# A change to a kernel

A Trainium2 kernel in Tile for eight cores. Each change is traced through the code before it is run; then its result is given, and at the end why.

## The inputs

From the reference program:

~~~python
kernel_name = 'mk_seq_preln_d1_jaxref_r4_24bb2b'
~~~

The reference program's inputs, by name, type and shape, before any split over the cores:

~~~text
L0_attn_x: bfloat16 [2, 2048, 256]
L0_attn_Wq: bfloat16 [256, 256]
L0_attn_Wk: bfloat16 [64, 256]
L0_attn_Wv: bfloat16 [64, 256]
L0_attn_Wg: bfloat16 [64, 256]
L0_attn_Wo: bfloat16 [256, 256]
L0_attn_q_gain: bfloat16 [16]
L0_attn_lambda_param: bfloat16 [16]
L0_ffn_gate_w: bfloat16 [16, 256]
L0_ffn_gate_b: bfloat16 [16]
L0_ffn_We1: bfloat16 [16, 256, 128]
L0_ffn_be1: bfloat16 [16, 128]
L0_ffn_We2: bfloat16 [16, 128, 256]
L0_ffn_be2: bfloat16 [16, 256]
L0_ffn_We3: bfloat16 [16, 256, 128]
L0_ffn_be3: bfloat16 [16, 128]
L0_ffn_ws1: bfloat16 [256, 256]
L0_ffn_bs1: bfloat16 [256]
L0_ffn_ws2: bfloat16 [256, 256]
L0_ffn_bs2: bfloat16 [256]
L0_ffn_ws3: bfloat16 [256, 256]
L0_ffn_bs3: bfloat16 [256]
~~~

## The kernel

This version passes the check below. Parts that the changes do not touch are left out, as marked.

~~~python
import math
import ml_dtypes
import numpy as np
import concourse.bass as bass
from concourse import mybir
from concourse.kernels.custom_comms.mesh import (
    tile_mesh_allgather_device,
    tile_mesh_alltoall_device,
)
F = mybir.dt.float32
B = mybir.dt.bfloat16
AF = mybir.ActivationFunctionType
ALU = mybir.AluOpType
AX = mybir.AxisListType
RG = [list(range(8))]
S = 2048
D = 256
NT = S // 128
NE = 16
EPS_F = 1.1920928955078125e-07
def input_shard_spec():
    heads = ("core_a", "core_b")
    return {
        "L0_attn_x": ("hbm", None, None),
        "L0_attn_Wq": (heads, None),
        "L0_attn_Wk": (heads, None),
        "L0_attn_Wv": (heads, None),
        "L0_attn_Wg": (heads, None),
        "L0_attn_q_gain": (heads,),
        "L0_attn_lambda_param": (heads,),
    }
# ... lines 32 to 43 left out
    ident = np.eye(128, dtype=np.float32)
    cmask = np.where(k[:, None] <= k[None, :], np.float32(3e38), np.float32(0))
# ... lines 46 to 53 left out
    km = np.zeros((128, 2), np.float32)
    for p in range(128):
        q = p % 32
        km[p, 0] = 1.0 if (q < 8 or q == 16) else 0.0
        km[p, 1] = 1.0 if (8 <= q < 16 or q == 17) else 0.0
    return dict(sel=sel.astype(bf), rot=np.ascontiguousarray(rot), cst=cst, iblk=iblk.astype(bf), km=km)
def kernel(tc, ins, outs):
    nc = tc.nc
    out = outs[0]
    T = {k: nc.inline_tensor(v, name="tbl_" + k) for k, v in _tables().items()}
    x = ins["L0_attn_x"]
    I32 = mybir.dt.int32
    SC = 1.0 / math.sqrt(8.0)
    ISSUE = object()
    def rsqrt(pool, xin, shape, nm):
        y = pool.tile(shape, F, name=nm + "y")
        a = pool.tile(shape, F, name=nm + "a")
        nc.vector.tensor_scalar(a[:].bitcast(I32), xin[:].bitcast(I32), 1, None, op0=ALU.logical_shift_right)
        nc.vector.tensor_scalar(y[:].bitcast(I32), a[:].bitcast(I32), -1.0, float(0x5F3759DF), op0=ALU.mult, op1=ALU.add)
        for _ in range(2):
            nc.vector.tensor_tensor(a[:], y[:], y[:], op=ALU.mult)
            nc.vector.scalar_tensor_tensor(a[:], a[:], -0.5, xin[:], op0=ALU.mult, op1=ALU.mult)
            nc.vector.scalar_tensor_tensor(y[:], a[:], 1.5, y[:], op0=ALU.add, op1=ALU.mult)
        return y
    with (
# ... lines 79 to 83 left out
        tc.tile_pool(name="dram", bufs=1, space=bass.MemoryType.DRAM) as dp,
    ):
        pvbank = ps_m.tile([128, 512], F, name="pvbank")
        mbank = ps_m.tile([128, 512], F, name="mbank")
        turn = {"now": 0}
        def behind(inst, prev):
            if prev is not None:
                tc.add_manual_dep(
                    inst.ins,
                    prev.ins.name,
                    mybir.DependencyInfo(mybir.DependencyClass.NoSync, mybir.DependencyReason.DATA),
                    reason="issue order",
                )
        marks = {}
        def stile(name):
            return ps_s.tile([128, 1024], F, name=name, tag="s")
        class Part:
            def __init__(self, lo, count):
                self.lo, self.count = lo, count
            def f(self, a=0, b=None):
                hi = self.lo + (self.count if b is None else b)
                return mbank[:, 128 * (self.lo + a) : 128 * hi]
            def b(self, a=0, b=None):
                return self.f(a, b).bitcast(B)
        class Filler:
            def __init__(self, gen):
                self.gen, self.open, self.dead = gen, False, False
                self.go(None)
            def go(self, part):
                try:
                    v = self.gen.send(part)
                except StopIteration:
                    self.dead, self.open = True, False
                    return
                self.open = v is None
                if v is not None:
                    self.lo, self.hi, self.wait, self.rank = v
        wall = cp.tile([112, D], B, name="wall")
        xt = [cp.tile([128, 4, D], B, name=f"x{g}") for g in range(4)]
        nc.sync.dma_start(out=xt[0][:, 0:2, :], in_=x[0, 0:256, :].rearrange("(t p) d -> p t d", p=128))
        gl = cp.tile([128, 24], B, name="gl")
        nc.scalar.dma_start(out=gl[:, 0:4], in_=ins["L0_attn_q_gain"][:].partition_broadcast(128))
        nc.scalar.dma_start(out=wall[64:80, :], in_=ins["L0_attn_Wk"][:, :])
        nc.sync.dma_start(out=wall[0:64, :], in_=ins["L0_attn_Wq"][:, :])
        nc.scalar.dma_start(out=wall[80:96, :], in_=ins["L0_attn_Wv"][:, :])
        nc.sync.dma_start(out=wall[96:112, :], in_=ins["L0_attn_Wg"][:, :])
        warm = cp.tile([1, 2], F, name="warm")
        nc.vector.memset(warm[:], 1.0)
        nc.scalar.activation(warm[:, 1:2], warm[:, 0:1], AF.Sqrt)
        cst = cp.tile([128, 256], B, name="cst")
        ident = cst[:, 0:128]
        cmask = cst[:, 128:256]
        nc.gpsimd.memset(ident, 0.0)
        nc.gpsimd.affine_select(out=ident, in_=ident, compare_op=ALU.not_equal, fill=1.0, base=0, pattern=[[-1, 128]], channel_multiplier=1)
        nc.gpsimd.memset(cmask, 3e38)
        nc.gpsimd.affine_select(out=cmask, in_=cmask, compare_op=ALU.is_ge, fill=0.0, base=0, pattern=[[1, 128]], channel_multiplier=-1)
        rot = cp.tile([128, NT, 2, 16], F, name="rot")
        nc.gpsimd.dma_start(out=rot[:], in_=T["rot"][:, :, :, :])
        nc.sync.dma_start(out=xt[0][:, 2:4, :], in_=x[0, 256:512, :].rearrange("(t p) d -> p t d", p=128))
        nc.sync.dma_start(out=gl[:, 4:8], in_=ins["L0_attn_lambda_param"][:].partition_broadcast(128))
        km = cp.tile([128, 2], F, name="km")
        nc.sync.dma_start(out=km[:], in_=T["km"][:, :])
        for g in range(1, 4):
            nc.sync.dma_start(out=xt[g][:], in_=x[0, 512 * g : 512 * g + 512, :].rearrange("(t p) d -> p t d", p=128))
# ... lines 148 to 150 left out
        for g in range(4):
            t = cp.tile([128, 4, 128], B, name=f"yst{g}")
# ... lines 153 to 157 left out
        we1 = cp.tile([128, 18, 2, 128], B, name="we1")
        we3 = cp.tile([128, 18, 2, 128], B, name="we3")
        we2 = cp.tile([128, 18, D], B, name="we2")
        lr1 = cp.tile([128, 18, 128], B, name="lr1")
        lr3 = cp.tile([128, 18, 128], B, name="lr3")
        won = cp.tile([128, 2, D], B, name="won")
        nc.sync.dma_start(out=won[:], in_=ins["L0_attn_Wo"][:, :].rearrange("(c n) k -> n c k", c=2))
        woi = cp.tile([128, 4, D], B, name="woi")
        nc.sync.dma_start(out=woi[64:128, :, :], in_=T["iblk"][:, :, :])
        gwn = cp.tile([16, D], B, name="gwn")
# ... lines 168 to 176 left out
        sel = cp.tile([16, 16, 128], B, name="sel")
        nc.sync.dma_start(out=sel[:], in_=T["sel"][:, :, :])
        be2 = cp.tile([17, D], B, name="be2")
        nc.sync.dma_start(out=be2[0:16, :], in_=ins["L0_ffn_be2"][:, :])
        nc.sync.dma_start(out=be2[16:17, :], in_=ins["L0_ffn_bs2"][:].rearrange("(o d) -> o d", o=1))
        nc.sync.dma_start(out=gl[:, 8:24], in_=ins["L0_ffn_gate_b"][:].partition_broadcast(128))
        wT = cp.tile([128, 2, 112], B, name="wT")
        def proj_weights():
            pw = stile("pw")[:, 0:256].bitcast(B)
            for c in range(2):
                nc.tensor.transpose(pw[:, 128 * c : 128 * c + 112], wall[:, 128 * c : 128 * c + 128], ident[0:112, 0:112])
            nc.vector.tensor_copy(wT[:], pw[:, 0:256].rearrange("p (c o) -> p c o", c=2)[:, :, 0:112])
        gain5 = cp.tile([128, 5], F, name="gain5")
        nc.vector.memset(gain5[:], 1.0)
        nc.vector.tensor_copy(gain5[:, 0:4], gl[:, 0:4])
        lam8 = cp.tile([128, 8], F, name="lam8")
        nc.vector.memset(lam8[:], 1.0)
        nc.vector.tensor_copy(lam8[:, 4:8], gl[:, 4:8])
        QT, KA, KB, V = [], [], [], []
        qtoks, ktoks = [], []
        negmax = cp.tile([128, NT, 4, 2], B, name="negmax")
        nc.gpsimd.memset(negmax[:], 0.0)
        for g in range(4):
            qtoks.append(cp.tile([128, 4, 128], B, name=f"qtok{g}"))
            ktoks.append(cp.tile([128, 4, 128], B, name=f"ktok{g}"))
            V.append(cp.tile([128, 4, 2, 9], B, name=f"v{g}"))
            QT.append(cp.tile([128, 512], B, name=f"QT{g}"))
            KA.append(cp.tile([128, 512], B, name=f"KA{g}"))
            KB.append(cp.tile([128, 512], B, name=f"KB{g}"))
        def clear_tokens():
            for g in range(4):
                qtok, ktok, vt = qtoks[g], ktoks[g], V[g]
                nc.gpsimd.memset(qtok[:], 0.0)
                nc.gpsimd.memset(ktok[:], 0.0)
                nc.gpsimd.memset(ktok[:].rearrange("p t (h r) -> p t h r", h=4)[:, :, :, 16:18], 1.0)
                nc.gpsimd.tensor_copy(qtok[:].rearrange("p t (h r) -> p t h r", h=4)[:, :, :, 16:18], negmax[:, 4 * g : 4 * g + 4])
                nc.gpsimd.memset(vt[:, :, :, 8:9], 1.0)
        def prologue(g, t0, nt, first, qk_only=None, act=False, lag=2):
            xg = xt[g]
            tp = cp if first else wp
            qtok, ktok = qk_only or (qtoks[g], ktoks[g])
            nm = f"{g}_{t0}"
            fs = "_f" if first else ""
            xT = tp.tile([128, 2, 4, 128], B, name=f"xT{fs}")
            qk = tp.tile([128, 4, 112], F, name=f"qk{fs}")
            sq = tp.tile([128, 4, 80], F, name=f"sq{fs}")
            st = tp.tile([128, 4, 6], F, name=f"st{fs}")
            mv = tp.tile([128, 4, 2], F, name=f"mv{fs}")
            us = range(0, nt, 2)
            xc = tp.tile([128, 4, D], B, name=f"xc{fs}")
            for t in range(nt):
                bn = nc.vector.bn_stats(st[:, t, :], xg[:, t0 + t, :])
                if not first and not qk_only and not act:
                    behind(bn, marks.get("kb"))
            for t in range(nt):
                nc.vector.bn_aggr(mv[:, t, :], st[:, t, :])
                nc.vector.tensor_scalar(xc[:, t, :], xg[:, t0 + t, :], mv[:, t, 0:1], None, op0=ALU.subtract)
            q = yield 2 * len(us), 2 * len(us), 0, 1
            pxs = []
            for u in us:
                px = stile(f"px{nm}")[:, 0:256].bitcast(B) if first else q.b(u, u + 2)
                for i in range(2):
                    for c in range(2):
                        o = (c * 2 + i) * 128
                        nc.tensor.transpose(px[:, o : o + 128], xc[:, u + i, 128 * c : 128 * c + 128], ident)
                pxs.append(px)
            yield None
            for u, px in zip(us, pxs):
                nc.vector.tensor_copy(xT[:, :, u : u + 2, :], px.rearrange("p (c t n) -> p c t n", c=2, t=2))
            q = yield 2 * len(us), 2 * len(us), 0, 1
            pqs = []
            for u in us:
                pq = stile(f"pq{nm}")[:, 0:256] if first else q.f(u, u + 2)
                pqv = pq[:, 0:224].rearrange("p (t o) -> p t o", t=2)
                for i in range(2):
                    for c in range(2):
                        nc.tensor.matmul(pqv[:, i, :], xT[:, c, u + i, :], wT[:, c, :], start=(c == 0), stop=(c == 1))
                pqs.append(pqv)
            yield None
            for u, pqv in zip(us, pqs):
                if act:
                    nc.scalar.activation(sq[:, u : u + 2, :], pqv[:, :, 0:80], AF.Square)
                    nc.scalar.copy(qk[:, u : u + 2, :], pqv)
                else:
                    nc.vector.tensor_copy(qk[:, u : u + 2, :], pqv)
            if not act:
                (nc.vector if qk_only else nc.gpsimd).tensor_tensor(sq[:, 0:nt, :], qk[:, 0:nt, 0:80], qk[:, 0:nt, 0:80], op=ALU.mult)
            qa = tp.tile([128, 4, 5, 16], F, name=f"qa{fs}")
            qb = tp.tile([128, 4, 5, 16], F, name=f"qb{fs}")
            qv = qk[:, 0:nt, 0:80].rearrange("p t (h r) -> p t h r", h=5)
            rt = rot[:, 4 * g + t0 : 4 * g + t0 + nt, :, :]
            cs = rt[:, :, 0, :].unsqueeze(2).broadcast_to([128, nt, 5, 16])
            sn = rt[:, :, 1, :].unsqueeze(2)
            vr = tp.tile([128, nt, 6], F, name=f"vr{nt}{fs}")
            ss = tp.tile([128, nt, 5], F, name=f"ss{nt}{fs}")
            nc.vector.tensor_scalar(vr[:, :, 5:6], mv[:, 0:nt, 1:2], 1e-5, None, op0=ALU.add)
            nc.vector.tensor_reduce(ss[:], sq[:, 0:nt, :].rearrange("p t (h r) -> p t h r", h=5), axis=AX.X, op=ALU.add)
            nc.vector.scalar_tensor_tensor(vr[:, :, 0:5], vr[:, :, 5:6].broadcast_to([128, nt, 5]), 16 * EPS_F, ss[:], op0=ALU.mult, op1=ALU.add)
            re = nc.vector if first or qk_only else nc.gpsimd
            if first:
                sr = tp.tile([128, nt, 6], F, name=f"sr{nt}{fs}")
                nc.scalar.activation(sr[:], vr[:], AF.Sqrt)
            re.tensor_tensor(qa[:, 0:nt], qv, cs, op=ALU.mult)
            re.tensor_tensor(qb[:, 0:nt, :, 0:8], qv[:, :, :, 8:16], sn[:, :, :, 0:8].broadcast_to([128, nt, 5, 8]), op=ALU.mult)
            re.tensor_tensor(qb[:, 0:nt, :, 8:16], qv[:, :, :, 0:8], sn[:, :, :, 8:16].broadcast_to([128, nt, 5, 8]), op=ALU.mult)
            re.tensor_tensor(qa[:, 0:nt], qa[:, 0:nt], qb[:, 0:nt], op=ALU.add)
            if first:
                rr = tp.tile([128, nt, 6], F, name=f"rs{nt}{fs}")
                nc.vector.reciprocal(rr[:], sr[:])
            else:
                rr = rsqrt(tp, vr, [128, nt, 6], f"rr{nt}")
            rg = tp.tile([128, nt, 5], F, name=f"rg{nt}{fs}")
            nc.vector.scalar_tensor_tensor(rg[:], rr[:, :, 0:5], 4.0, gain5[:].unsqueeze(1).broadcast_to([128, nt, 5]), op0=ALU.mult, op1=ALU.mult)
            qd = qtok[:, t0 : t0 + nt, :].rearrange("p t (h r) -> p t h r", h=4)[:, :, :, 0:16]
            kd = ktok[:, t0 : t0 + nt, :].rearrange("p t (h r) -> p t h r", h=4)[:, :, :, 0:16]
            nc.vector.tensor_tensor(qd, qa[:, 0:nt, 0:4, :], rg[:, :, 0:4].unsqueeze(3).broadcast_to([128, nt, 4, 16]), op=ALU.mult)
            nc.vector.tensor_tensor(
                kd, qa[:, 0:nt, 4:5, :].broadcast_to([128, nt, 4, 16]), rg[:, :, 4:5].unsqueeze(3).broadcast_to([128, nt, 4, 16]), op=ALU.mult
            )
            if not qk_only:
                vg = tp.tile([128, nt, 32], F, name=f"vg{nt}{fs}")
                nc.vector.tensor_tensor(vg[:], qk[:, 0:nt, 80:112], rr[:, :, 5:6].broadcast_to([128, nt, 32]), op=ALU.mult)
            q = yield 2 * len(us), 2 * len(us), 0 if act else lag, 1
            pks = []
            for u in us:
                pk = stile(f"pk{nm}")[:, 0:256].bitcast(B) if first else q.b(u, u + 2)
                for i in range(2):
                    nc.tensor.transpose(pk[:, 128 * i : 128 * i + 128], qtok[:, t0 + u + i, :], ident)
                    nc.tensor.transpose(pk[:, 256 + 128 * i : 384 + 128 * i], ktok[:, t0 + u + i, :], ident)
                pks.append(pk)
            yield None
            for u, pk in zip(us, pks):
                o = 128 * (t0 + u)
                nc.vector.tensor_copy(QT[g][:, o : o + 256], pk[:, 0:256])
                nc.vector.tensor_scalar(KA[g][:, o : o + 256], pk[:, 256:512], km[:, 0:1], None, op0=ALU.mult)
                marks["kb"] = nc.vector.tensor_scalar(KB[g][:, o : o + 256], pk[:, 256:512], km[:, 1:2], None, op0=ALU.mult)
            if qk_only:
                return
            eg = tp.tile([128, nt, 16], F, name=f"eg{nt}{fs}")
            nc.scalar.activation(eg[:], vg[:, :, 16:32], AF.Tanh, scale=0.5)
            for c in range(2):
                nc.vector.scalar_tensor_tensor(
                    V[g][:, t0 : t0 + nt, c, 0:8], eg[:, :, 8 * c : 8 * c + 8], 1.0, vg[:, :, 8 * c : 8 * c + 8], op0=ALU.add, op1=ALU.mult
                )
        def row_maxima():
            mask = cp.tile([128, 128], F, name="rmask")
            pt = stile("rmt")[:, 0:64].bitcast(B)
            nc.tensor.transpose(pt, cmask, ident)
            nc.vector.tensor_scalar(mask[:], pt, 1.0, 2e38, op0=ALU.min, op1=ALU.mult)
            nc.vector.tensor_scalar(mask[:], mask[:], -1e38, None, op0=ALU.add)
            toks = (qtoks[3], ktoks[3])
            for tk in toks:
                nc.vector.memset(tk[:], 0.0)
            proj_weights()
            for g in range(4):
                f = Filler(prologue(g, 0, 4, False, toks))
                while not f.dead:
                    f.go(None if f.open else Part(0, 4))
            for i in range(NT):
                g, nb = i // 4, i // 4 + 1
                pm = wp.tile([128, 8, 5], F, name="rpm")
                nc.vector.memset(pm[:], -3e38)
                for h in range(4):
                    for c in range(2):
                        for b in range(nb):
                            w = 512 if b < g else 128 * (i % 4 + 1)
                            ps = stile("rmx")
                            nc.tensor.matmul(
                                ps[:, 0:w],
                                QT[g][32 * h : 32 * h + 32, 128 * (i % 4) : 128 * (i % 4) + 128],
                                (KA, KB)[c][b][32 * h : 32 * h + 32, 0:w],
                                start=True,
                                stop=True,
                                tile_position=(32 * h, 0),
                            )
                            o = 2 * h + c
                            if b == g:
                                dg = wp.tile([128, 128], F, name="rdg")
                                nc.vector.tensor_tensor(dg[:], ps[:, w - 128 : w], mask[:], op=ALU.min)
                                nc.vector.tensor_reduce(pm[:, o, 4:5], dg[:], axis=AX.X, op=ALU.max)
                                w -= 128
                            if w:
                                nc.vector.tensor_reduce(pm[:, o, b : b + 1], ps[:, 0:w], axis=AX.X, op=ALU.max)
                nc.vector.tensor_reduce(negmax[:, i].rearrange("p h c -> p (h c)"), pm[:], axis=AX.X, op=ALU.max, negate=True)
        snds = {}
        def geom(ci, j):
            q0 = 256 * ci
            qlo = max(q0, 128 * j)
            return q0, qlo, q0 + 256 - qlo
        def qk_mm(ci, j):
            q0, qlo, w = geom(ci, j)
            g = q0 // 512
            kk = slice((j % 4) * 128, (j % 4) * 128 + 128)
            qs = slice(qlo - 512 * g, qlo - 512 * g + w)
            ss = [ps_s.tile([128, 2, 512], F, name=f"s_{ci}_{j}_{hp}", tag="s") for hp in range(2)]
            for c in range(2):
                K = (KA if c == 0 else KB)[j // 4]
                for h in (2, 3, 0, 1):
                    nc.tensor.matmul(
                        ss[h // 2][:, h % 2, c * w : c * w + w],
                        K[32 * h : 32 * h + 32, kk],
                        QT[g][32 * h : 32 * h + 32, qs],
                        start=True,
                        stop=True,
                        tile_position=(32 * h, 0),
                    )
            return ss
        def exp_mask(ci, j, hp, ss):
            q0, qlo, w = geom(ci, j)
            p = pp.tile([128, 2, 512], B, name=f"p_{ci}_{j}_{hp}", tag="p")
            nc.scalar.activation(p[:, :, 0 : 2 * w], ss[hp][:, :, 0 : 2 * w], AF.Exp, scale=SC)
            if 128 * j >= q0:
                pm = p[:, :, 0 : 2 * w].rearrange("p b (c w) -> p b c w", c=2)
                for b in range(2):
                    nc.vector.tensor_tensor(
                        pm[:, b, :, 0:128], pm[:, b, :, 0:128], cmask.unsqueeze(1).broadcast_to([128, 2, 128]), op=ALU.min
                    )
            return p
        def pv_mm(ci, j, ps, pvv):
            q0, qlo, w = geom(ci, j)
            for h in range(4):
                for c in range(2):
                    for i in range(w // 128):
                        qb = (qlo - q0) // 128 + i
                        o = c * w + 128 * i
                        nc.tensor.matmul(
                            pvv[:, qb, c * 4 + h, :],
                            ps[h // 2][:, h % 2, o : o + 128],
                            V[j // 4][:, j % 4, c, :],
                            start=False,
                            stop=True,
                            skip_group_check=True,
                        )
        rcvs = {}
        def finish_chunk(ci, pvv):
            g, t0 = ci // 2, 2 * (ci % 2)
            rec = wp.tile([128, 2, 8, 1], F, name="rec")
            nc.vector.reciprocal(rec[:], pvv[:, :, :, 8:9])
            nc.vector.tensor_tensor(rec[:, :, :, 0], rec[:, :, :, 0], lam8[:].unsqueeze(1).broadcast_to([128, 2, 8]), op=ALU.mult)
            a = wp.tile([128, 2, 8, 8], F, name="a")
            nc.vector.tensor_tensor(a[:], pvv[:, :, :, 0:8], rec[:].broadcast_to([128, 2, 8, 8]), op=ALU.mult)
            yv = ystage[g][:, t0 : t0 + 2, 0:64].rearrange("p q (h r) -> p q h r", h=4)
            nc.vector.tensor_tensor(yv[:, :, :, 0:8], a[:, :, 0:4, :], a[:, :, 4:8, :], op=ALU.subtract)
            nc.vector.tensor_tensor(yv[:, :, :, 8:16], a[:, :, 0:4, :], a[:, :, 4:8, :], op=ALU.add)
            q = yield 1, 1, 1, 0
            py = q.b()
            for i in range(2):
                nc.tensor.transpose(py[:, 128 * i : 128 * i + 128], ystage[g][:, t0 + i, :], ident)
            yield None
            if ci < 6:
                if ci % 2 == 0:
                    snds[g] = cp.tile([128, 8, 64], B, name=f"snd{ci}")
                hf = ci % 2
                nc.vector.tensor_copy(snds[g][:, 4 * hf : 4 * hf + 4, :].rearrange("p s t -> p (s t)"), py[:, 0:256])
                if hf == 0:
                    return
                f, sd, hb = g, snds[g], 64
            else:
                sd = cp.tile([128, 8, 32], B, name=f"snd{ci}")
                nc.vector.tensor_copy(sd[:].rearrange("p s t -> p (s t)"), py[:, 0:256])
                f, hb = ci - 3, 32
            rcv = cp.tile([128, 8, hb], B, name=f"rcv{ci}")
            tile_mesh_alltoall_device(tc, rcv[:], sd[:], replica_groups=RG, stream="yx")
            rcvs[f] = rcv
        W = {}
        def weights():
            lg = cp.tile([16, 1], F, name="lg")
            behind(nc.vector.tensor_copy(lg[:], gwn[:, 255:256]), marks["kb"])
            gwc = cp.tile([16, D], B, name="gwc")
            nc.vector.tensor_scalar(gwc[:], gwn[:], lg[:], None, op0=ALU.subtract)
            gT = cp.tile([128, 2, 16], B, name="gT")
            W["gT"] = gT
            W["gb"] = cp.tile([128, 16], F, name="gb")
            nc.vector.tensor_copy(W["gb"][:], gl[:, 8:24])
            for rp in range(2):
                q = yield 2, 2, 0, 1
                po = q.b()
                for r in range(2):
                    for c in range(2):
                        o = r * 256 + c * 128
                        nc.tensor.transpose(po[0:64, o : o + 128], won[:, c, 64 * (2 * rp + r) : 64 * (2 * rp + r) + 64], ident)
                yield None
                nc.vector.tensor_scalar(
# ... lines 460 to 463 left out
            for c in range(2):
                nc.tensor.transpose(pb[:, 64 * c : 64 * c + 16], gwc[:, 128 * c : 128 * c + 128], ident[0:16, 0:16])
            yield None
            nc.vector.tensor_copy(gT[:], pb[:, 0:128].rearrange("p (c e) -> p c e", c=2)[:, :, 0:16])
            for wt, lr, bi, bsx in ((we1, lr1, "L0_ffn_be1", "L0_ffn_bs1"), (we3, lr3, "L0_ffn_be3", "L0_ffn_bs3")):
                for e in range(0, 18, 2):
                    eng = nc.gpsimd if e % 4 == 0 else nc.vector
                    eng.tensor_tensor(
                        wt[:, e : e + 2], wt[:, e : e + 2], lr[:, e : e + 2, :].unsqueeze(2).broadcast_to([128, 2, 2, 128]), op=ALU.subtract
                    )
                    if e % 4 == 2:
                        yield 0, 0, 0, 1
                        yield None
                nc.sync.dma_start(out=wt[127:128, 0:16, 1, :], in_=ins[bi][:, :].unsqueeze(0))
                nc.sync.dma_start(out=wt[127:128, 16:18, 1, :], in_=ins[bsx][:].rearrange("(o e i) -> o e i", o=1, e=2))
            nc.gpsimd.tensor_scalar(we2[:, 16:18, :], we2[:, 16:18, :], 0.5, None, op0=ALU.mult)
            nc.gpsimd.tensor_scalar(be2[:], be2[:], 2.0, None, op0=ALU.mult)
            W["ready"] = True
        def ffn(f, last):
# ... lines 483 to 499 left out
            x2 = wp.tile([n, D], F, name=f"x2{n}")
            st = wp.tile([n, 6], F, name=f"st2{n}")
# ... lines 502 to 506 left out
            mv = wp.tile([n, 2], F, name=f"mv2{n}")
            nc.vector.bn_aggr(mv[:], st[:])
            ve = wp.tile([n, 1], F, name=f"ve2{n}")
            nc.vector.tensor_scalar(ve[:], mv[:, 1:2], 1e-5, None, op0=ALU.add)
            rs = rsqrt(wp, ve, [n, 1], f"rs{n}")
            xn = wp.tile([n, D], B, name=f"xn2{n}")
# ... lines 513 to 519 left out
            xT = wp.tile([128, 2, n], B, name=f"xT2{n}")
# ... lines 521 to 526 left out
            mx = wp.tile([n, 1], F, name=f"mx{n}")
            nc.vector.tensor_reduce(mx[:], pg[0:n, 0:16], axis=AX.X, op=ALU.max, negate=True)
            lg = pg[0:n, 0:16]
            if not last:
                lg = wp.tile([n, 16], F, name=f"lg{n}")
                nc.vector.tensor_copy(lg[:], pg[0:n, 0:16])
                lg = lg[:]
            hT = wp.tile([128, 18, n], B, name=f"hT{n}")
            cT = wp.tile([17, n], B, name=f"cT{n}")
            def gate():
                ex = wp.tile([n, 16], F, name=f"ex{n}")
                se = wp.tile([n, 1], F, name=f"se{n}")
                nc.scalar.activation(ex[:], lg, AF.Exp, bias=mx[:], accum_out=se[:])
                ri = wp.tile([n, 1], F, name=f"ri{n}")
                nc.vector.reciprocal(ri[:], se[:])
                og = wp.tile([n, 16], F, name=f"og{n}")
                sc = wp.tile([n, 16], F, name=f"sc{n}")
# ... lines 544 to 546 left out
                pm = wp.tile([n, 4, 2], F, name=f"pm{n}")
                nc.vector.tensor_reduce(pm[:], sv, axis=AX.X, op=ALU.max)
                gs = wp.tile([n, 4, 2], F, name=f"gs{n}")
                nc.vector.tensor_reduce(gs[:], sv, axis=AX.X, op=ALU.add)
                cr = wp.tile([n, 4, 1], F, name=f"cr{n}")
                nc.vector.tensor_tensor(cr[:], pm[:, :, 0:1], pm[:, :, 1:2], op=ALU.add)
                nc.vector.tensor_tensor(cr[:], cr[:], gs[:, :, 0:1], op=ALU.max)
                g8 = wp.tile([n, 8], F, name=f"g8{n}")
                nc.vector.memset(g8[:, 4:8], -1e30)
                nc.vector.tensor_tensor(g8[:, 0:4].unsqueeze(2), cr[:], gs[:, :, 1:2], op=ALU.max)
                t8 = wp.tile([n, 8], F, name=f"t8{n}")
                nc.vector.max(t8[:], g8[:])
                kp = wp.tile([n, 4], F, name=f"kp{n}")
                nc.vector.tensor_scalar(kp[:], g8[:, 0:4], t8[:, 1:2], -1e30, op0=ALU.is_lt, op1=ALU.mult)
                sm = wp.tile([n, 16], F, name=f"sm{n}")
# ... lines 562 to 567 left out
                s8 = wp.tile([n, 8], F, name=f"s8{n}")
                nc.vector.max(s8[:], sm[:])
                cb = wp.tile([n, 17], B, name=f"cb{n}")
# ... lines 571 to 573 left out
            def up(e0, ne, ph):
                for a, wt in enumerate((we1, we3)):
                    for e in range(ne):
                        for c in range(2):
                            nc.tensor.matmul(ph[a][:, e * n : e * n + n], wt[:, e0 + e, c, :], xT[:, c, :], start=(c == 0), stop=(c == 1))
            def post(e0, ne, ph):
                w = ne * n
                he = wp.tile([128, 512], F, name="he")
                nc.scalar.activation(he[:, 0:w], ph[0], AF.Tanh, scale=0.5)
                hu = wp.tile([128, 512], B, name="hu")
                nc.vector.scalar_tensor_tensor(hu[:, 0:w], he[:, 0:w], 1.0, ph[0], op0=ALU.add, op1=ALU.mult)
                nc.vector.tensor_tensor(hT[:, e0 : e0 + ne, :].rearrange("p e t -> p (e t)"), hu[:, 0:w], ph[1], op=ALU.mult)
            def down(po, a, b):
                if a == 0:
                    nc.tensor.matmul(po[0:n, 0:D], cT[:], be2[:], start=True, stop=False)
                for e in range(a, b):
                    nc.tensor.matmul(po[0:n, 0:D], hT[:, e, :], we2[:, e, :], start=(e == a and a > 0), stop=(e == b - 1))
            if last:
                cb = gate()
                big = [ps_s.tile([128, 2, 512], F, name=f"sf_{e0}", tag="s") for e0 in range(2)]
# ... lines 594 to 598 left out
                for e0, ne, ph in batches:
                    w = ne * n
                    he = wp.tile([128, 512], F, name="he")
# ... lines 602 to 610 left out
                cbig = ps_s.tile([128, 16, n], F, name="cbig", tag="s")
                for e in range(16):
                    nc.tensor.matmul(cbig[:, e, :], sel[:, e, :], cT[0:16, :], start=True, stop=True)
                for e in (0, 8):
                    nc.vector.tensor_tensor(hT[:, e : e + 8, :], hT[:, e : e + 8, :], cbig[:, e : e + 8, :], op=ALU.mult)
# ... lines 616 to 618 left out
            else:
# ... lines 620 to 622 left out
                cbb = wp.tile([128, 16, n], B, name=f"cbb{n}")
# ... lines 624 to 629 left out
                def comb(lo, hi):
                    for e in range(lo, hi, 2):
                        h = hT[:, e : e + 2, :].rearrange("p e t -> p (e t)")
                        eng = nc.gpsimd if n == 128 else nc.vector
                        eng.tensor_tensor(h, h, cbb[:, e : e + 2, :].rearrange("p e t -> p (e t)"), op=ALU.mult)
                while "ready" not in W:
                    yield 0, 0, 0, 4
                    yield None
                while True:
                    now = turn["now"]
                    if t_comb is None and now >= t_gate + 3:
                        q = yield 1, 1, 0, 2
                        pc = q.b()
                        nc.tensor.transpose(pc[0:17, 0:n], cb[:], ident[0:n, 0:n])
                        yield None
                        nc.vector.tensor_copy(cT[:], pc[0:17, 0:n])
                        cd = dp.tile([16, n], B, name=f"cd{nm}")
# ... lines 647 to 649 left out
                    elif done >= parts[0][1]:
# ... lines 651 to 655 left out
                        if b == 18:
                            break
                        nc.vector.tensor_tensor(x2[:], po[0:n, 0:D], x2[:], op=ALU.add)
                    elif e0 < 18:
                        q = yield 2, 4, 0, 4
                        ne = min(q.count // 2 * k, 18 - e0)
                        h = q.count // 2
                        ph = [q.f(0, h)[:, 0 : ne * n], q.f(h, 2 * h)[:, 0 : ne * n]]
# ... lines 664 to 666 left out
                        e0 += ne
                    else:
                        yield 0, 0, 0, 4
                        yield None
                    if t_comb is not None and turn["now"] >= t_comb and done < e0:
                        hi = e0 if e0 == 18 else e0 // 2 * 2
                        comb(done, min(hi, 16))
                        done = hi
            ot = wp.tile([n, D], B, name=f"ot{n}")
            nc.vector.tensor_tensor(ot[:], po[0:n, 0:D], x2[:], op=ALU.add)
            al = wp.tile([n, 8, D], B, name=f"al{n}")
            tile_mesh_allgather_device(tc, al[:], ot[:], "R p f -> S p R f", replica_groups=RG, stream="out")
# ... lines 679 to 685 left out
        def do_pv(u):
            ci, j, ps = u
            if ci not in pvs:
                pv = pvbank[:, 256 * (ci % 2) : 256 * (ci % 2) + 256]
                nc.vector.memset(pv[:, 0:144], 0.0)
                pvs[ci] = pv[:, 0:144].rearrange("p (q h v) -> p q h v", q=2, h=8)
            pv_mm(ci, j, ps, pvs[ci])
            if j == 2 * ci + 1:
                return finish_chunk(ci, pvs[ci])
        active = []
        def close_parts():
            turn["now"] += 1
            for f in active:
                if f.open:
                    f.go(None)
            active[:] = [f for f in active if not f.dead]
        def open_parts():
            used = 0
            for f in sorted(active, key=lambda f: f.rank):
                if f.wait > 0:
                    f.wait -= 1
                elif f.lo <= 4 - used:
                    n = min(f.hi, 4 - used)
                    n = 2 if n == 3 else n
                    part = Part(used, n)
                    used += n
                    f.go(part)
            active[:] = [f for f in active if not f.dead]
        def run_all():
            while active:
                close_parts()
                open_parts()
        plan = {
            1: [lambda: prologue(1, 0, 4, False, lag=1)],
            3: [weights],
            9: [lambda: ffn(0, False), lambda: prologue(2, 0, 4, False)],
            23: [lambda: ffn(1, False)],
            30: [lambda: prologue(3, 0, 4, False)],
            45: [lambda: ffn(2, False)],
            59: [lambda: ffn(3, False)],
        }
        pa = Filler(prologue(0, 0, 2, True, act=True))
        gsq = cp.tile([1, 5], F, name="gsq")
        gflag = cp.tile([1, 1], I32, name="gflag")
        nc.vector.tensor_tensor(gsq[:, 0:4], gl[0:1, 0:4], gl[0:1, 0:4], op=ALU.mult)
        nc.vector.tensor_reduce(gsq[:, 4:5], gsq[:, 0:4], axis=AX.X, op=ALU.max)
        nc.vector.tensor_scalar(gflag[:], gsq[:, 4:5], 100.0, None, op0=ALU.is_gt)
        big_gain = nc.values_load(
            gflag[0:1, 0:1], engines=[mybir.EngineType.PE, mybir.EngineType.DVE], min_val=0, max_val=1
        )
        with tc.If(big_gain != 0, preferred_fallthrough_block=False):
            row_maxima()
        clear_tokens()
        with tc.manual_schedule(engines={mybir.EngineType.PE, mybir.EngineType.Activation}):
            pa.go(Part(0, 2))
            proj_weights()
            pa.go(None)
            pa.go(Part(0, 2))
            pa.go(None)
            pb = Filler(prologue(0, 2, 2, False, act=True))
            pb.go(Part(0, 2))
            pa.go(Part(0, 2))
            pb.go(None)
            pb.go(Part(2, 2))
            pa.go(None)
            pend = None
            s_next = qk_mm(*units[0])
            pb.go(None)
            active.append(pb)
            for ui, (ci, j) in enumerate(units):
                cur = s_next
                p0 = exp_mask(ci, j, 0, cur)
                close_parts()
                if ui + 1 < len(units):
                    s_next = qk_mm(*units[ui + 1])
                if pend is not None:
                    fin = do_pv(pend)
                    if fin is not None:
                        active.append(Filler(fin))
                for fac in plan.get(ui, []):
                    active.append(Filler(fac()))
                open_parts()
                p1 = exp_mask(ci, j, 1, cur)
                pend = (ci, j, [p0, p1])
            active.append(Filler(do_pv(pend)))
            run_all()
            active.append(Filler(ffn(4, True)))
            run_all()
~~~

## The check

Each version is built for the chip and then run in the instruction-level simulator with its race detector on. The run must end, and the outputs must be finite and agree with the reference within bounds. A version can fail by a data race, a semaphore race, a deadlock, NaN or inf, wrong values, a read of memory that it has not written, or a refusal by the build. The simulator fills memory that was never written with NaN and refuses most reads of bytes that still belong to an earlier tile. Tile gives a tile its slot at its first write; tiles of one tag take their slots in the order in which the code first writes them, while other ready work may be reordered; a deadlock over slots is found when the kernel is built.

## Change 1, to the kernel above

~~~diff
--- before.py
+++ after.py
@@ -194,8 +194,6 @@
         nc.vector.tensor_copy(lam8[:, 4:8], gl[:, 4:8])
         QT, KA, KB, V = [], [], [], []
         qtoks, ktoks = [], []
-        negmax = cp.tile([128, NT, 4, 2], B, name="negmax")
-        nc.gpsimd.memset(negmax[:], 0.0)
         for g in range(4):
             qtoks.append(cp.tile([128, 4, 128], B, name=f"qtok{g}"))
             ktoks.append(cp.tile([128, 4, 128], B, name=f"ktok{g}"))
@@ -203,18 +201,72 @@
             QT.append(cp.tile([128, 512], B, name=f"QT{g}"))
             KA.append(cp.tile([128, 512], B, name=f"KA{g}"))
             KB.append(cp.tile([128, 512], B, name=f"KB{g}"))
-        def clear_tokens():
-            for g in range(4):
-                qtok, ktok, vt = qtoks[g], ktoks[g], V[g]
-                nc.gpsimd.memset(qtok[:], 0.0)
-                nc.gpsimd.memset(ktok[:], 0.0)
-                nc.gpsimd.memset(ktok[:].rearrange("p t (h r) -> p t h r", h=4)[:, :, :, 16:18], 1.0)
-                nc.gpsimd.tensor_copy(qtok[:].rearrange("p t (h r) -> p t h r", h=4)[:, :, :, 16:18], negmax[:, 4 * g : 4 * g + 4])
-                nc.gpsimd.memset(vt[:, :, :, 8:9], 1.0)
-        def prologue(g, t0, nt, first, qk_only=None, act=False, lag=2):
+        for g in range(4):
+            nc.gpsimd.memset(qtoks[g][:], 0.0)
+            nc.gpsimd.memset(ktoks[g][:], 0.0)
+            nc.gpsimd.memset(ktoks[g][:].rearrange("p t (h r) -> p t h r", h=4)[:, :, :, 16:18], 1.0)
+            nc.gpsimd.memset(V[g][:, :, :, 8:9], 1.0)
+        gsq = cp.tile([1, 5], F, name="gsq")
+        gflag = cp.tile([1, 1], I32, name="gflag")
+        nc.vector.tensor_tensor(gsq[:, 0:4], gl[0:1, 0:4], gl[0:1, 0:4], op=ALU.mult)
+        nc.vector.tensor_reduce(gsq[:, 4:5], gsq[:, 0:4], axis=AX.X, op=ALU.max)
+        nc.vector.tensor_scalar(gflag[:], gsq[:, 4:5], -1.0, None, op0=ALU.is_gt)
+        big_gain = nc.values_load(gflag[0:1, 0:1], engines=[mybir.EngineType.PE, mybir.EngineType.DVE], min_val=0, max_val=1)
+        rowmask = cp.tile([128, 128], F, name="rowmask")
+        rowmax = cp.tile([128, 8, 8], F, name="rowmax")
+        def pk_mm(g, t, pk, o):
+            nc.tensor.transpose(pk[:, o : o + 128], qtoks[g][:, t, :], ident)
+            nc.tensor.transpose(pk[:, 256 + o : 384 + o], ktoks[g][:, t, :], ident)
+        def pk_post(g, t, pk):
+            o = 128 * t
+            nc.vector.tensor_copy(QT[g][:, o : o + 256], pk[:, 0:256])
+            nc.vector.tensor_scalar(KA[g][:, o : o + 256], pk[:, 256:512], km[:, 0:1], None, op0=ALU.mult)
+            return nc.vector.tensor_scalar(KB[g][:, o : o + 256], pk[:, 256:512], km[:, 1:2], None, op0=ALU.mult)
+        def row_maxima(g, t0, nt, q):
+            bank = q.f()
+            pt = q.b(0, 1)
+            nc.tensor.transpose(pt[:, 0:128], cmask, ident)
+            nc.vector.tensor_scalar(rowmask[:], pt[:, 0:128], 1.0, 2e38, op0=ALU.min, op1=ALU.mult)
+            nc.vector.tensor_scalar(rowmask[:], rowmask[:], -1e38, None, op0=ALU.add)
+            for u in range(t0, t0 + nt, 2):
+                pk = q.b(0, 2)
+                for i in range(2):
+                    pk_mm(g, u + i, pk, 128 * i)
+                pk_post(g, u, pk)
+            def scores(dst, i, o, b, a, w):
+                h = o // 2
+                nc.tensor.matmul(
+                    dst,
+                    QT[g][32 * h : 32 * h + 32, 128 * i : 128 * i + 128],
+                    (KA, KB)[o % 2][b][32 * h : 32 * h + 32, a : a + w],
+                    start=True,
+                    stop=True,
+                    tile_position=(32 * h, 0),
+                )
+            for i in range(t0, t0 + nt):
+                for o in range(8):
+                    for b in range(g):
+                        scores(bank, i, o, b, 0, 512)
+                        nc.vector.tensor_reduce(rowmax[:, o, b : b + 1], bank, axis=AX.X, op=ALU.max)
+                bv = bank.rearrange("p (o k) -> p o k", o=4)
+                for kt in range(i + 1):
+                    for ob in (0, 4):
+                        for o in range(4):
+                            scores(bv[:, o, :], i, ob + o, g, 128 * kt, 128)
+                        if kt == i:
+                            nc.vector.tensor_tensor(bv, bv, rowmask[:].unsqueeze(1).broadcast_to([128, 4, 128]), op=ALU.min)
+                        nc.vector.tensor_reduce(rowmax[:, ob : ob + 4, g + kt : g + kt + 1], bv, axis=AX.X, op=ALU.max)
+                nc.vector.tensor_reduce(
+                    qtoks[g][:, i, :].rearrange("p (h r) -> p h r", h=4)[:, :, 16:18],
+                    rowmax[:].rearrange("p (h c) s -> p h c s", c=2)[:, :, :, 0 : g + i + 1],
+                    axis=AX.X,
+                    op=ALU.max,
+                    negate=True,
+                )
+        def prologue(g, t0, nt, first, act=False, lag=2):
             xg = xt[g]
             tp = cp if first else wp
-            qtok, ktok = qk_only or (qtoks[g], ktoks[g])
+            qtok, ktok = qtoks[g], ktoks[g]
             nm = f"{g}_{t0}"
             fs = "_f" if first else ""
             xT = tp.tile([128, 2, 4, 128], B, name=f"xT{fs}")
@@ -226,7 +278,7 @@
             xc = tp.tile([128, 4, D], B, name=f"xc{fs}")
             for t in range(nt):
                 bn = nc.vector.bn_stats(st[:, t, :], xg[:, t0 + t, :])
-                if not first and not qk_only and not act:
+                if not act:
                     behind(bn, marks.get("kb"))
             for t in range(nt):
                 nc.vector.bn_aggr(mv[:, t, :], st[:, t, :])
@@ -260,7 +312,7 @@
                 else:
                     nc.vector.tensor_copy(qk[:, u : u + 2, :], pqv)
             if not act:
-                (nc.vector if qk_only else nc.gpsimd).tensor_tensor(sq[:, 0:nt, :], qk[:, 0:nt, 0:80], qk[:, 0:nt, 0:80], op=ALU.mult)
+                nc.gpsimd.tensor_tensor(sq[:, 0:nt, :], qk[:, 0:nt, 0:80], qk[:, 0:nt, 0:80], op=ALU.mult)
             qa = tp.tile([128, 4, 5, 16], F, name=f"qa{fs}")
             qb = tp.tile([128, 4, 5, 16], F, name=f"qb{fs}")
             qv = qk[:, 0:nt, 0:80].rearrange("p t (h r) -> p t h r", h=5)
@@ -272,7 +324,7 @@
             nc.vector.tensor_scalar(vr[:, :, 5:6], mv[:, 0:nt, 1:2], 1e-5, None, op0=ALU.add)
             nc.vector.tensor_reduce(ss[:], sq[:, 0:nt, :].rearrange("p t (h r) -> p t h r", h=5), axis=AX.X, op=ALU.add)
             nc.vector.scalar_tensor_tensor(vr[:, :, 0:5], vr[:, :, 5:6].broadcast_to([128, nt, 5]), 16 * EPS_F, ss[:], op0=ALU.mult, op1=ALU.add)
-            re = nc.vector if first or qk_only else nc.gpsimd
+            re = nc.vector if first else nc.gpsimd
             if first:
                 sr = tp.tile([128, nt, 6], F, name=f"sr{nt}{fs}")
                 nc.scalar.activation(sr[:], vr[:], AF.Sqrt)
@@ -293,71 +345,26 @@
             nc.vector.tensor_tensor(
                 kd, qa[:, 0:nt, 4:5, :].broadcast_to([128, nt, 4, 16]), rg[:, :, 4:5].unsqueeze(3).broadcast_to([128, nt, 4, 16]), op=ALU.mult
             )
-            if not qk_only:
-                vg = tp.tile([128, nt, 32], F, name=f"vg{nt}{fs}")
-                nc.vector.tensor_tensor(vg[:], qk[:, 0:nt, 80:112], rr[:, :, 5:6].broadcast_to([128, nt, 32]), op=ALU.mult)
-            q = yield 2 * len(us), 2 * len(us), 0 if act else lag, 1
+            vg = tp.tile([128, nt, 32], F, name=f"vg{nt}{fs}")
+            nc.vector.tensor_tensor(vg[:], qk[:, 0:nt, 80:112], rr[:, :, 5:6].broadcast_to([128, nt, 32]), op=ALU.mult)
+            q = yield 4, 4, 0 if act else lag, 1
+            with tc.If(big_gain != 0, preferred_fallthrough_block=False):
+                row_maxima(g, t0, nt, q)
             pks = []
             for u in us:
                 pk = stile(f"pk{nm}")[:, 0:256].bitcast(B) if first else q.b(u, u + 2)
                 for i in range(2):
-                    nc.tensor.transpose(pk[:, 128 * i : 128 * i + 128], qtok[:, t0 + u + i, :], ident)
-                    nc.tensor.transpose(pk[:, 256 + 128 * i : 384 + 128 * i], ktok[:, t0 + u + i, :], ident)
+                    pk_mm(g, t0 + u + i, pk, 128 * i)
                 pks.append(pk)
             yield None
             for u, pk in zip(us, pks):
-                o = 128 * (t0 + u)
-                nc.vector.tensor_copy(QT[g][:, o : o + 256], pk[:, 0:256])
-                nc.vector.tensor_scalar(KA[g][:, o : o + 256], pk[:, 256:512], km[:, 0:1], None, op0=ALU.mult)
-                marks["kb"] = nc.vector.tensor_scalar(KB[g][:, o : o + 256], pk[:, 256:512], km[:, 1:2], None, op0=ALU.mult)
-            if qk_only:
-                return
+                marks["kb"] = pk_post(g, t0 + u, pk)
             eg = tp.tile([128, nt, 16], F, name=f"eg{nt}{fs}")
             nc.scalar.activation(eg[:], vg[:, :, 16:32], AF.Tanh, scale=0.5)
             for c in range(2):
                 nc.vector.scalar_tensor_tensor(
                     V[g][:, t0 : t0 + nt, c, 0:8], eg[:, :, 8 * c : 8 * c + 8], 1.0, vg[:, :, 8 * c : 8 * c + 8], op0=ALU.add, op1=ALU.mult
                 )
-        def row_maxima():
-            mask = cp.tile([128, 128], F, name="rmask")
-            pt = stile("rmt")[:, 0:64].bitcast(B)
-            nc.tensor.transpose(pt, cmask, ident)
-            nc.vector.tensor_scalar(mask[:], pt, 1.0, 2e38, op0=ALU.min, op1=ALU.mult)
-            nc.vector.tensor_scalar(mask[:], mask[:], -1e38, None, op0=ALU.add)
-            toks = (qtoks[3], ktoks[3])
-            for tk in toks:
-                nc.vector.memset(tk[:], 0.0)
-            proj_weights()
-            for g in range(4):
-                f = Filler(prologue(g, 0, 4, False, toks))
-                while not f.dead:
-                    f.go(None if f.open else Part(0, 4))
-            for i in range(NT):
-                g, nb = i // 4, i // 4 + 1
-                pm = wp.tile([128, 8, 5], F, name="rpm")
-                nc.vector.memset(pm[:], -3e38)
-                for h in range(4):
-                    for c in range(2):
-                        for b in range(nb):
-                            w = 512 if b < g else 128 * (i % 4 + 1)
-                            ps = stile("rmx")
-                            nc.tensor.matmul(
-                                ps[:, 0:w],
-                                QT[g][32 * h : 32 * h + 32, 128 * (i % 4) : 128 * (i % 4) + 128],
-                                (KA, KB)[c][b][32 * h : 32 * h + 32, 0:w],
-                                start=True,
-                                stop=True,
-                                tile_position=(32 * h, 0),
-                            )
-                            o = 2 * h + c
-                            if b == g:
-                                dg = wp.tile([128, 128], F, name="rdg")
-                                nc.vector.tensor_tensor(dg[:], ps[:, w - 128 : w], mask[:], op=ALU.min)
-                                nc.vector.tensor_reduce(pm[:, o, 4:5], dg[:], axis=AX.X, op=ALU.max)
-                                w -= 128
-                            if w:
-                                nc.vector.tensor_reduce(pm[:, o, b : b + 1], ps[:, 0:w], axis=AX.X, op=ALU.max)
-                nc.vector.tensor_reduce(negmax[:, i].rearrange("p h c -> p (h c)"), pm[:], axis=AX.X, op=ALU.max, negate=True)
         snds = {}
         def geom(ci, j):
             q0 = 256 * ci
@@ -725,17 +732,7 @@
             59: [lambda: ffn(3, False)],
         }
         pa = Filler(prologue(0, 0, 2, True, act=True))
-        gsq = cp.tile([1, 5], F, name="gsq")
-        gflag = cp.tile([1, 1], I32, name="gflag")
-        nc.vector.tensor_tensor(gsq[:, 0:4], gl[0:1, 0:4], gl[0:1, 0:4], op=ALU.mult)
-        nc.vector.tensor_reduce(gsq[:, 4:5], gsq[:, 0:4], axis=AX.X, op=ALU.max)
-        nc.vector.tensor_scalar(gflag[:], gsq[:, 4:5], 100.0, None, op0=ALU.is_gt)
-        big_gain = nc.values_load(
-            gflag[0:1, 0:1], engines=[mybir.EngineType.PE, mybir.EngineType.DVE], min_val=0, max_val=1
-        )
-        with tc.If(big_gain != 0, preferred_fallthrough_block=False):
-            row_maxima()
-        clear_tokens()
+        pa = Filler(prologue(0, 0, 2, True, act=True))
         with tc.manual_schedule(engines={mybir.EngineType.PE, mybir.EngineType.Activation}):
             pa.go(Part(0, 2))
             proj_weights()
@@ -743,11 +740,11 @@
             pa.go(Part(0, 2))
             pa.go(None)
             pb = Filler(prologue(0, 2, 2, False, act=True))
+            pa.go(Part(0, 4))
             pb.go(Part(0, 2))
-            pa.go(Part(0, 2))
+            pa.go(None)
             pb.go(None)
             pb.go(Part(2, 2))
-            pa.go(None)
             pend = None
             s_next = qk_mm(*units[0])
             pb.go(None)
~~~

### Trace

1. Hunks in order.
 - Setup: `negmax` and `clear_tokens` go. Token and `V` memsets run inline on gpsimd. `gsq`, `gflag` and `big_gain` move up, with the threshold 100.0 now -1.0. New `cp` tiles are `rowmask` (512 B per partition) and `rowmax` (256 B).
 - New `pk_mm`, `pk_post` and `row_maxima(g, t0, nt, q)`, working in `mbank`.
 - `prologue` loses `qk_only`; the `behind` condition, the `sq` engine and `re` are simplified.
 - The third yield becomes `4, 4`, followed by `tc.If(big_gain != 0 ...)` around `row_maxima`, then the transposes.
 - The old `row_maxima` goes. The old flag block is replaced by a second `pa = Filler(...)`.
 - `pa` takes `Part(0, 4)` and finishes before `pb.go(None)`.

2. Is the branch taken? `gsq[:, 4:5]` is a maximum of squares, at least 0, and the test is `> -1.0`. `gflag` is therefore 1 for finite gains, and all five prologues (0/0, 0/2, 1, 2, 3) run `row_maxima`. The new path is executed in the check.

3. Doubled `pa`. The first Filler runs to its first yield: `st_f`, `mv_f` and `xc_f` are written; `xT_f`, `qk_f` and `sq_f` are made but never written, so they take no slot. The second Filler writes new tiles of the same tags. The first ones have no access after that yield, so their slots come free in program order even with one buffer. This is waste, not a cycle.

4. Moved flag and tokens. `gl[0:1, 0:4]` is written by the scalar-queue DMA before `gsq` reads it. `I32` is defined at the top. Columns 16:18 of `ktok` become 1 and those of `qtok` 0 by memset; `qd` and `kd` write only 0:16. No read of an old `negmax` remains in the printed lines. Space: 768 B is added and 256 B of `negmax` goes, along with the old mask tiles.

5. Part sizes. `bank = q.f()` needs 512 columns. `pa` gets `Part(0, 4)` explicitly. `pb` and prologues 1 to 3 yield `4, 4`, and `elif f.lo <= 4 - used` opens them only with `used == 0`, so n = 4. When a `finish_chunk` of rank 0 holds one quarter, the prologue simply is not opened. `close_parts` finishes open parts before the next `open_parts`. Whole-bank use does not overlap another open part.

6. Timing of `pb`. It yields `4, 4, 0, 1` before the unit loop, opens at ui=0 and closes at ui=1, before `qk_mm(*units[ui + 1])`. If the units run by chunk (their definition is left out), unit 2 is the first to need tokens 256 to 511, and its `qk_mm` is emitted after that close. Prologue 1 opens at ui=1 and 2, waits at 3, opens at 4 and closes at 5, before unit 6 is emitted. Program order holds.

7. Indices of `row_maxima`. For g=0, i=0: no `b`; kt=0 writes slot 0; the final reduce reads `0:1`. For g=1, i=2: slot 0 from b=0, slots 1 to 3 from kt 0..2, reduce reads `0:4`. For g=3, i=3: slots 0 to 2, then 3 to 6, reduce reads `0:7` of 8. Every slot is written before it is read.
 The mask is 1e38 for key ≤ query and -1e38 otherwise, applied at kt == i. The result goes to `qtoks[g][:, i, ...][16:18]`, (h, c) matching o = 2h + c. Then `pk_mm` after the If transposes the updated tokens and `pk_post` rewrites QT. The arithmetic is that of a shifted softmax, so the values should agree.

8. Operands. `tensor_tensor(bv, bv, rowmask...)` has one PSUM input and one SBUF input, with fp32 PSUM output: legal by the Trainium skill's PSUM page, which allows one PSUM tensor input. Only PE and DVE appear in the If, the two engines named in `values_load`. Whether `tc.If` is accepted inside `manual_schedule` is not shown by the printed lines; the verdict does not rest on it.

9. TensorE writes in the first score loop. `scores(bank, i, o, b, 0, 512)` is followed by a `tensor_reduce` of `bank`. The next `scores` overwrites `bank`, so it must follow that VectorE read, which must follow the earlier matmul. Consecutive matmuls here, even of different h, are separated by the DVE. This loop closes.

10. TensorE writes in the second loop: is there a separator between row tiles?
 `for o in range(4): scores(bv[:, o, :], i, ob + o, g, 128 * kt, 128)` with `h = o // 2` and `tile_position=(32 * h, 0)`.
 For ob=0 the four matmuls have h = 0, 0, 1, 1, hence row tiles 0, 0, 32, 32. For ob=4: 64, 64, 96, 96.
 Destinations are columns 0, 128, 256 and 384 of fp32: bytes 0, 512, 1024 and 1536 of the same 2 KiB bank, all 128 partitions. Each has K=32. No DVE instruction stands between the second and the third; the reduce comes after the fourth.

11. Does anything order the second and third? The bytes are disjoint. Both are on TensorE, so only queue order holds. The Trainium skill's TensorE page says matmuls in different row groups run concurrently, with starts about 4 ns apart; at 128 columns they overlap. In-order completion does not separate their streams. The PSUM page states that different row tiles may not access one bank at the same time, that software must synchronise them, and that such writes raise the collision error, or give silently wrong sums at very small widths. Tile gives two TensorE instructions only queue order and excepts exactly this case from its bank safety.

12. Does the passing code face the same pattern? In `qk_mm` the target is `ss[h // 2][:, h % 2, ...]` of a `[128, 2, 512]` fp32 tile: each h has its own 2 KiB bank. The removed `row_maxima` gave each matmul its own `stile`. The new loop is the first place where row tiles 0 and 32 share a bank. It is met at `pa.go(Part(0, 4))`, with g=0, i=0, kt=0, ob=0, before any attention unit.

13. Remaining places. `start=True` clears the written-bits of the whole bank, but every score is a single matmul, so nothing accumulated is lost. `pt` and `pk` transposes use all 128 rows, so they share row groups with their neighbours. `marks["kb"]` is set outside the If, and prologue 1's `bn_stats` comes after `pb`'s last `pk_post` with no If between. The `s` slots: `next1` takes the third slot, and `next0` waits for the first exp of the current unit, emitted earlier; no If stands in that chain.

14. Weighing. Values, slots, indices and parts hold. The fault met first is the pair o=1 and o=2 of the first `row_maxima`: two row tiles of TensorE writing one PSUM bank with nothing between them, on a branch always taken. The forecast is a bank conflict reported as a data race. The lesser risk is the builder's handling of the If inside the manual schedule.

Verdict before the run: it fails with a data race (chance of passing: 24 in 100).

### Result

The version failed with a data race.

~~~text
concourse.bass_interp.WorkerRaceCondition: Worker process crashed during simulation: 1 (exit code 1), 2 (exit code 1), 3 (exit code 1), 4 (exit code 1), 5 (exit code 1), 6 (exit code 1), 7 (exit code 1), 8 (exit code 1)
Worker 1 raised bass_rust.PsumBankConflict: PSUM bank conflict (core 0): PE WRITE(mbank_112) and the earlier PE WRITE(mbank_112) both use PSUM bank 7, partitions 0-31, and nothing orders them: the earlier instruction is PE instruction #34 and engine PE is only synchronized with PE instructions through #30. PSUM collision: two Tensor Engine matmuls from different row tiles (stationary operands at SBUF partitions 0 and 32, tiling mode 32x128) write the same PSUM bank quadrant (partitions 0-127 and 0-127) without ordering. The PE array runs different row tiles of one tiling mode concurrently; on  [cut]
Prior Instruction I-338 :  PE Matmult out=[dt.float32@mbank_112_set+128:[[512, 128], [1, 128]]] in=[dt.bfloat16@KB0_197_set:[[512, 32], [1, 128]], dt.bfloat16@QT0_195_set:[[512, 32], [1, 128]]] start_tensor_calc=True stop_tensor_calc=True tile_size=(32, 128) tile_position=(0, 0) ldweights=False  layer=timed_kernel
Current Instruction I-339 :  PE Matmult out=[dt.float32@mbank_112_set+256:[[512, 128], [1, 128]]] in=[dt.bfloat16@KA0_196_set+16384:[[512, 32], [1, 128]], dt.bfloat16@QT0_195_set+16384:[[512, 32], [1, 128]]] start_tensor_calc=True stop_tensor_calc=True tile_size=(32, 128) tile_position=(32, 0) ldweights=False  layer=timed_kernel
Prior Instruction Traceback:
File "kernel.py", line 743, in kernel
pa.go(Part(0, 4))
File "kernel.py", line 114, in go
v = self.gen.send(part)
File "kernel.py", line 352, in prologue
row_maxima(g, t0, nt, q)
File "kernel.py", line 255, in row_maxima
~~~

## Trying a fix

Step 10 found it. I-338 is `o=1` (KB0, row tile 0, `mbank_112_set+128`); I-339 is `o=2` (KA0, row tile 32, `+256`), both in bank 7. PE is synchronized only through #30, the earlier matmul is #34. A group must hold one head, with VectorE between heads.

~~~diff
--- before.py
+++ after.py
@@ -249,12 +249,12 @@
                         scores(bank, i, o, b, 0, 512)
                         nc.vector.tensor_reduce(rowmax[:, o, b : b + 1], bank, axis=AX.X, op=ALU.max)
-                bv = bank.rearrange("p (o k) -> p o k", o=4)
+                bv = bank[:, 0:256].rearrange("p (o k) -> p o k", o=2)
                 for kt in range(i + 1):
-                    for ob in (0, 4):
-                        for o in range(4):
+                    for ob in (0, 2, 4, 6):
+                        for o in range(2):
                             scores(bv[:, o, :], i, ob + o, g, 128 * kt, 128)
                         if kt == i:
-                            nc.vector.tensor_tensor(bv, bv, rowmask[:].unsqueeze(1).broadcast_to([128, 4, 128]), op=ALU.min)
-                        nc.vector.tensor_reduce(rowmax[:, ob : ob + 4, g + kt : g + kt + 1], bv, axis=AX.X, op=ALU.max)
+                            nc.vector.tensor_tensor(bv, bv, rowmask[:].unsqueeze(1).broadcast_to([128, 2, 128]), op=ALU.min)
+                        nc.vector.tensor_reduce(rowmax[:, ob : ob + 2, g + kt : g + kt + 1], bv, axis=AX.X, op=ALU.max)
                 nc.vector.tensor_reduce(
                     qtoks[g][:, i, :].rearrange("p (h r) -> p h r", h=4)[:, :, 16:18],
~~~

Both matmuls of a group now use one row tile. The next head overwrites bytes that `tensor_reduce` reads, so it waits for VectorE, which waited for both matmuls. All eight `o` rows and the same slots of `rowmax` are filled; no space is added. The 512-column loop was already separated. The risk left is a fault hidden behind this one, in the branches inside the manual schedule or in later prologues; passing looks more likely than not. Chance of passing: 73 in 100.

The patched version passed the check.

The run shows that the two-wide groups raise no conflict and, as the threshold `-1.0` still sends every finite gain into the branch, that the outputs agree on the test inputs with the branch taken; the patched version was not run on a chip. The patch cures the fault, as VectorE work now stands between heads. It gives up the four-wide groups: the masks and `tensor_reduce` calls of the second loop double in number.

## Why change 1 failed

The deciding rule is on the Trainium skill's PSUM page: different row tiles may not write one bank at the same time, and software must order them. Under Tile two TensorE writes to one tile, with no other engine's access between them, get queue order only, which does not cover row tiles. Before the change the old `row_maxima` gave each matmul its own `stile`.

A chip would be harmed: that page measures error 1004 at 4 or more fp32 columns per matmul, and here there are 128.

The trace in hindsight. The forecast was right, by the right cause. Step 10 decided it, with step 11 on queue order and step 2 on the branch being taken; step 12 named the place. The patched version, which takes the If and passes, settles step 8's doubt about an If inside `manual_schedule`. It also runs the taken branch that the first collision had cut short, and the outputs agree within bounds for the test inputs, as step 7 expected. That does not check the row maxima themselves, since a softmax gives the same values for any shift that keeps it in range; larger gains were not tried. Step 6's unit order and step 13's three slots rest on left-out lines. The doubled `pa` of step 3 stands in the patched version too, harmless there.

To carry over. When matmuls of different row tiles of one tiling mode (here `tile_position=(32 * h, 0)`) write the same quadrant of one PSUM bank, check that every two that differ in row tile are ordered by more than TensorE's queue, including inside a branch that the test inputs skip.
